# A change to a kernel

A Trainium2 kernel in raw Bass for eight cores. Each change is traced through the code before it is run; then its result is given, and at the end why.

## The inputs

From the reference program:

~~~python
kernel_name = 'mk_macaron_d1_jaxref_1024_81fb5f'
~~~

The reference program's inputs, by name, type and shape, before any split over the cores:

~~~text
L0_attn_u: float32 [8, 2048, 1024]
L0_attn_W_in: float32 [1024, 4384]
L0_attn_conv_w: float32 [2304, 4]
L0_attn_conv_b: float32 [2304]
L0_attn_dt_bias: float32 [32]
L0_attn_A_log: float32 [32]
L0_attn_norm_w: float32 [2048]
L0_attn_norm_b: float32 [2048]
L0_attn_W_out: float32 [2048, 1024]
L0_ffn_qweights: int32 [6, 1024, 1024]
L0_ffn_scales: float32 [6, 1024, 64]
L0_ffn_biases: float32 [6, 1024]
L0_ffn_lora_a: float32 [6, 32, 1024]
L0_ffn_lora_b: float32 [6, 1024, 32]
L0_ffn_ln_gamma: float32 [3, 1024]
L0_ffn_ln_beta: float32 [3, 1024]
~~~

## The kernel

This version passes the check below. Parts that the changes do not touch are left out, as marked.

~~~python
import numpy as np
import ml_dtypes
import concourse.bass as bass
import concourse.mybir as mybir
from concourse.bass_utils import run_bass_kernel_spmd
from concourse.alu_op_type import AluOpType
from contextlib import ExitStack
F32 = mybir.dt.float32
BF16 = mybir.dt.bfloat16
I32 = mybir.dt.int32
AF = mybir.ActivationFunctionType
OP = AluOpType
T = 2048
D = 1024
DI = 2048
DPROJ = 4384
# ... lines 17 to 23 stand in the diff
        "lsqm", "mu", "m2", "lvar", "lln", "lr", "nmr", "ha", "hw", "x1", "xst0", "xst1",
        "xst2", "l1mm", "l2mm", "yev", "ysq", "ystat", "yln", "yr", "ynm", "g", "res",
        "phase", "mconst", "mprep", "alx", "winc", "wi0", "wi1", "wi2", "wi3", "wi4", "wo0",
        "wo1", "xo0", "xo1", "xo2", "ost0", "ost1", "ost2", "projmm", "evac", "halo", "csil",
# ... lines 28 to 34 stand in the diff
    nc = bass.Bass("TRN2", target_bir_lowering=False)
    st = ExitStack()
    def din(name, shape, dt=F32):
        return nc.dram_tensor(name, shape, dt, kind="ExternalInput").ap()
# ... lines 39 to 53 left out
    cbias = din("cbias", [128, 18])
    dtb = din("dtb", [128, 1])
    alog = din("alog", [128, 1])
    identb = din("identb", [128, 128], BF16)
    trimask = din("trimask", [128, 128], BF16)
    mneg = din("mneg", [128, 512], BF16)
    onesbf = din("onesbf", [128, 128], BF16)
    onesf = din("onesf", [128, 128])
    i96 = din("i96", [96, 64], BF16)
    eind = din("eind", [96, 32 * 128], BF16)
    qind = din("qind", [12, 512], BF16)
    out_t = nc.dram_tensor("out", [D, T], F32, kind="ExternalOutput").ap()
    wdq = nc.dram_tensor("wdq", [6, D, D], BF16, kind="Internal").ap()
# ... lines 67 to 70 left out
    s = {n: st.enter_context(nc.semaphore(n)) for n in SEMS}
    def sb(stk, name, shape, dt=F32):
        return stk.enter_context(nc.sbuf_tensor(name, shape, dt))
    hb = sb(st, "hb", [128, 8 * T], BF16)
    onesb_sb = sb(st, "onesb_sb", [128, 128], BF16)
    bc_sb = sb(st, "bc_sb", [128, 48])
    lnw_sb = sb(st, "lnw_sb", [128, 24])
# ... lines 78 to 101 stand in the diff
        bnm = sb(fst, "bnm", [128, 3])
        evm_sb = sb(fst, "evm_sb", [128, 1])
        lbs = sb(fst, "lbs", [128, 4])
        rs = sb(fst, "rs", [128, 2])
        nwc_sb = sb(fst, "nwc_sb", [128, 16])
# ... lines 107 to 119 left out
        return (la_sb if och % 2 == 0 else lb_sb)[:]
# ... lines 121 to 138 stand in the diff
        bfm = sb(mst, "bfm", [128, 512], BF16)
        cfm = sb(mst, "cfm", [128, 2 * 512], BF16)
        btm = sb(mst, "btm", [128, 512], BF16)
        gms = sb(mst, "gms", [128, 2 * 512], BF16)
# ... lines 143 to 149 stand in the diff
        dtt = sb(mst, "dtt", [128, 128])
        dgt = sb(mst, "dgt", [128, 2 * 256])
        expa = sb(mst, "expa", [128, 3 * 512], BF16)
# ... lines 153 to 170 stand in the diff
            return [[] for _ in range(16)]
# ... lines 172 to 234 left out
    MIXORDER = mixer_order()
    UPOS = {u: i for i, u in enumerate(MIXORDER)}
    WORDER = [u for u in MIXORDER if u[0] in ("dt", "in", "z")]
    WPOS = {u: i for i, u in enumerate(WORDER)}
# ... lines 239 to 276 left out
    def hchunk(dc, t):
        return hb[:, dc * T + t * 512: dc * T + (t + 1) * 512]
    def ychunk(n, dc):
# ... lines 280 to 298 stand in the diff
            e.wait_ge(s["wb"], (0, 10, 16, 20, 48)[L])
        for dc in range(8):
            mm = e.matmul(out=bank(5), lhsT=onesb_sb[:], rhs=hchunk(dc, t),
                          start=dc == 0, stop=dc == 7)
        mm.then_inc(s["lsum"], 1)
        for dc in range(8):
            if dc % 4 == 0:
                e.wait_ge(s["xsq"], 2 * L + 1 + dc // 4)
            mm = e.matmul(out=bank(6), lhsT=onesb_sb[:], rhs=lsq[:, dc * 512:(dc + 1) * 512],
                          start=dc == 0, stop=dc == 7)
        mm.then_inc(s["lsqm"], 1)
    def pe_deq(e, k):
        w, dc = k // 8, k % 8
# ... lines 312 to 339 left out
        for dc in range(8):
# ... lines 341 to 363 left out
    def pe_linear(e, call, which, n):
# ... lines 365 to 375 left out
        for och in range(8):
# ... lines 377 to 379 left out
            for dc in range(8):
# ... lines 381 to 387 stand in the diff
            if which == 1 and call == 0 and n < 10 and och % 2 == 1:
# ... lines 389 to 404 left out
    def pe_ffn(e, call):
        if call == 0:
            e.wait_ge(s["c_small"], 16 * 8)
            e.wait_ge(s["bsp"], 4)
            for i in range(3):
# ... lines 410 to 423 stand in the diff
            return
# ... lines 425 to 427 left out
        elif kind == "in":
# ... lines 429 to 454 left out
        for dc in range(8):
# ... lines 456 to 503 left out
    def pe_xp(e, t, j):
# ... lines 505 to 507 left out
        src = xslot(t * 18 + 2 + j)
        for q in range(4):
            mm = e.transpose(out=ubank16(u)[:, q * 128:(q + 1) * 128],
                             in_=src[:, q * 128:(q + 1) * 128], identity=idb_sb[:])
        mm.then_inc(s["xpmm"], 1)
    def pe_decay(e, t, j):
        for h in (2 * j, 2 * j + 1):
            k = t * 32 + h
# ... lines 516 to 521 stand in the diff
            e.matmul(out=bank(4 + h % 2), lhsT=elhs[0:108, h * 128:(h + 1) * 128],
                     rhs=third(arhs, t)[0:108, :], start=False, stop=True).then_inc(s["emm"], 1)
    def pe_off(e, t, j):
# ... lines 525 to 527 left out
        if j == 0:
            e.wait_ge(s["sbc"], 16 * t + 16)
# ... lines 530 to 581 left out
    def pe_out(e, t, och):
# ... lines 583 to 585 left out
        for j in range(16):
# ... lines 587 to 589 left out
            if och == 0:
                e.wait_ge(s["yg"], t * 16 + j + 1)
            mm = e.matmul(out=ubank(u),
                          lhsT=wohalf(i)[:, j % 8 * 128:(j % 8 + 1) * 128],
                          rhs=yb[:, j * 512:(j + 1) * 512], start=j == 0, stop=j == 15)
            if j % 8 == 7:
# ... lines 596 to 607 stand in the diff
        pe_proj(e, ("dt", 1, 0))
# ... lines 609 to 615 left out
        for t in range(-1, 4):
# ... lines 617 to 647 left out
            if n < 4:
# ... lines 649 to 655 left out
                if n < 3:
# ... lines 657 to 667 stand in the diff
            e.tensor_copy(out=htile(L % 4, h),
                          in_=xhalf(j).rearrange("p (c t) -> p c t", c=4)).then_inc(s["xbc"], 1)
    def dve_ln_mid(e, L):
        e.wait_ge(s["lsum"], L + 1)
        e.tensor_scalar(out=mu_sb[:], in0=bank(5), scalar1=-1.0 / D, scalar2=None,
                        op0=OP.mult).then_inc(s["mu"], 1)
        e.wait_ge(s["lsqm"], L + 1)
        e.wait_ge(s["m2"], L + 1)
        e.scalar_tensor_tensor(out=v_sb[:], in0=bank(6), scalar=1.0 / D, in1=v_sb[:],
                               op0=OP.mult, op1=OP.subtract).then_inc(s["lvar"], 1)
    def dve_ln_scale(e, L, h):
        if h == 0:
            e.wait_ge(s["lr"], L + 1)
# ... lines 681 to 687 stand in the diff
    def dve_ln_shift(e, L, h):
        e.wait_ge(s["nmr"], L + 1)
        e.wait_ge(s["ha"], 2 * L + h + 1)
        a = e.tensor_tensor(out=htile(L % 4, h), in0=htile(L % 4, h),
                            in1=nmr_sb[:].unsqueeze(1).to_broadcast([128, 4, 512]), op=OP.add)
        if h == 1:
            a.then_inc(s["hw"], 1)
    def dve_ln_apply(e, L):
        for h in range(2):
            dve_ln_scale(e, L, h)
        for h in range(2):
            dve_ln_shift(e, L, h)
# ... lines 700 to 721 left out
    def dve_deq(e, k):
        w, dc = k // 8, k % 8
# ... lines 724 to 735 left out
        if even:
            e.tensor_scalar(out=nm[:], in0=rs[:, 0:1], scalar1=rs[:, 1:2], scalar2=-1.0 / D,
                            op0=OP.add, op1=OP.mult).then_inc(s["nm"], 1)
            e.wait_ge(s["nm"], (w // 2) * 8 + dc + 1)
        e.wait_ge(s["lomm"], k + 1)
        if w >= 4 and dc == 0:
            e.wait_ge(s["l1mm" if w == 4 else "l2mm"], 32)
            e.wait_ge(s["wdqst%d" % (w % 4)], 128)
# ... lines 744 to 755 stand in the diff
        e.wait_ge(s["wb"], 48)
        e.wait_ge(s["spl"], 30)
        e.tensor_copy(out=nwb.rearrange("p (j m) -> p j m", j=16),
                      in_=nwc_sb[:].unsqueeze(2).to_broadcast([128, 16, 128])
                      ).then_inc(s["nwp"], 1)
# ... lines 761 to 783 left out
    def dve_norm(e, N, h):
        e.wait_ge(s["yr"], N + 1)
        e.tensor_tensor(out=yhalf(N, h).rearrange("p (c t) -> p c t", c=4),
                        in0=yhalf(N, h).rearrange("p (c t) -> p c t", c=4),
                        in1=yr_sb[:].unsqueeze(1).to_broadcast([128, 4, 512]),
                        op=OP.mult).then_inc(s["ynm"], 1)
    def dve_res(e, call, n, och):
# ... lines 791 to 793 left out
        e.wait_ge(s["l2mm"], N * 8 + och + 1)
        e.scalar_tensor_tensor(out=hchunk(och, t), in0=bank(G % 3),
                               scalar=bc_sb[:, w * 8 + och:w * 8 + och + 1],
# ... lines 797 to 803 stand in the diff
                                   in0=htile(t, h), scalar=0.5,
                                   in1=xhalf(j).rearrange("p (c t) -> p c t", c=4),
                                   op0=OP.mult, op1=OP.add).then_inc(s["x1"], 1)
# ... lines 807 to 819 stand in the diff
        e.tensor_copy(out=bsp_sb[:, 0:48], in_=bc_sb[:]).then_inc(s["bsp"], 1)
        e.wait_ge(s["bsp"], 1)
        e.tensor_tensor(out=mu_sb[:, 0:48], in0=bc_sb[:], in1=bsp_sb[:, 0:48],
                        op=OP.subtract).then_inc(s["bsp"], 1)
        e.wait_ge(s["bsp"], 2)
        e.tensor_copy(out=bsp_sb[:, 48:96], in_=mu_sb[:, 0:48]).then_inc(s["bsp"], 1)
# ... lines 826 to 857 left out
    def dve_ffn(e, call):
        L0 = call * 8
# ... lines 860 to 872 stand in the diff
        for which, n in PHASES:
            N = call * 12 + n
# ... lines 875 to 886 stand in the diff
# ... lines 887 to 897 left out
                if call == 0 and n >= 10:
# ... lines 899 to 905 stand in the diff
                dve_ln_mid(e, n - 5)
            if n == 11:
                dve_hook(e, call, 2)
            for och in range(8):
# ... lines 910 to 920 left out
                if och == 4:
# ... lines 922 to 925 left out
                    if n < 2:
                        dve_ln_mid(e, L0 + 2 + n)
                    if call == 0 and n == 11:
# ... lines 929 to 940 stand in the diff
            e.wait_ge(s["adt"], t + 1)
            if t:
                e.wait_ge(s["expa"], t)
                e.wait_ge(s["spa"], 6 * t)
        e.tensor_tensor_scan(out=acum[:, q * 128:(q + 1) * 128], data0=onesf_sb[:],
                             data1=dta[:, q * 128:(q + 1) * 128], initial=0.0,
                             op0=OP.mult, op1=OP.add).then_inc(s["scan"], 1)
# ... lines 948 to 999 left out
    def dve_yo(e, t, j):
# ... lines 1001 to 1003 left out
        e.tensor_tensor(out=half(yos, k), in0=bank(7), in1=half(eas, k),
                        op=OP.mult).then_inc(s["yo"], 1)
    def dve_y(e, t, j):
        k = t * 16 + j
        e.wait_ge(s["ydmm"], k + 1)
        e.wait_ge(s["yo"], k + 1)
        e.tensor_tensor(out=half(yts, k), in0=bank(6), in1=half(yos, k),
                        op=OP.add).then_inc(s["ya"], 1)
        e.wait_ge(s["ya"], k + 1)
# ... lines 1013 to 1018 stand in the diff
        e.wait_ge(s["gsq"], t + 1)
        e.wait_ge(s["gm2"], t + 1)
        e.scalar_tensor_tensor(out=gvar[:], in0=ubank(("sq", t, 0)), scalar=1.0 / DI,
                               in1=gvar[:], op0=OP.mult, op1=OP.subtract).then_inc(s["gvar"], 1)
    def dve_sadd(e, t, q):
        for i in range(4):
            k = (t * 4 + q) * 4 + i
            e.wait_ge(s["stmm"], k + 1)
# ... lines 1027 to 1030 left out
    def dve_out(e, t, och):
        o = t * 8 + och
        x = xr[:, (o % 3) * 512:(o % 3) * 512 + 512]
        e.wait_ge(s["omm"], 2 * o + 2)
        e.wait_ge(s["xo%d" % (o % 3)], 16 * (o // 3 + 1))
        e.wait_ge(s["grr"], t + 1)
        e.tensor_tensor(out=ubank(("o", t, och)), in0=ubank(("o", t, och)), in1=grr[:],
                        op=OP.mult).then_inc(s["oscl"], 1)
        e.wait_ge(s["oscl"], o + 1)
        e.scalar_tensor_tensor(out=x, in0=ubank(("o", t, och)), scalar=bw_sb[:, och:och + 1],
                               in1=x, op0=OP.add, op1=OP.add).then_inc(s["oadd"], 1)
# ... lines 1042 to 1053 stand in the diff
        dve_silu(e, 0, 1)
        dve_tok(e, 0)
        dve_gmask(e, 0)
        for j in range(16):
            if j >= 1:
# ... lines 1059 to 1066 stand in the diff
            if t >= 0:
# ... lines 1068 to 1089 left out
            if n < 4:
                for kind, tt, i in loop2_units(t):
                    if kind == "st":
                        dve_sadd(e, n, i)
                    elif kind == "o":
                        dve_out(e, t, i)
# ... lines 1096 to 1108 stand in the diff
        e.wait_ge(s["mu"], L + 1)
        e.activation(out=v_sb[:], in_=mu_sb[:], func=AF.Square).then_inc(s["m2"], 1)
        e.wait_ge(s["lvar"], L + 1)
        e.activation(out=v_sb[:], in_=v_sb[:], func=AF.Ln, bias=eps_sb[:],
                     scale=1.0).then_inc(s["lln"], 1)
        e.wait_ge(s["lln"], L + 1)
        if L:
            e.wait_ge(s["hw"], L)
        e.activation(out=lr_sb[:], in_=v_sb[:], func=AF.Exp, scale=-0.5).then_inc(s["lr"], 1)
# ... lines 1118 to 1136 left out
        for dc in range(8):
# ... lines 1138 to 1148 left out
    def act_ffn(e, call):
        L0 = call * 8
        if call == 0:
            for dst, src in ((onesb_sb[:], onesbf), (sel_sb[:], seld), (bc_sb[:], biasc),
                             (lnw_sb[:], lnw3), (lnb_sb[:], lnb3), (evm_sb[:], evm),
                             (nwc_sb[:], nwc), (nbc_sb[:], nbc)):
                e.dma_start(out=dst, in_=src).then_inc(s["c_small"], 16)
            e.dma_start(out=la_f[:, 0:D], in_=lar[:, 0:D]).then_inc(s["c_la"], 16)
# ... lines 1157 to 1165 stand in the diff
                if n == 0:
                    act_ln_sq(e, L0 + 1)
# ... lines 1168 to 1183 left out
            if call == 0 and n in (9, 10):
                act_ln_r(e, n - 5)
            if call == 0 and n >= 9:
                act_wout(e, (2, 5, 7)[n - 9])
            if call == 0 and n == 10:
# ... lines 1189 to 1194 stand in the diff
                act_ln_sq(e, 6)
# ... lines 1196 to 1204 stand in the diff
        if U >= 3:
# ... lines 1206 to 1279 left out
    def act_gr(e, t):
        e.wait_ge(s["gvar"], t + 1)
        e.activation(out=gvar[:], in_=gvar[:], func=AF.Ln, bias=eps_sb[:], scale=1.0
                     ).then_inc(s["gln"], 1)
        e.wait_ge(s["gln"], t + 1)
        if t:
            e.wait_ge(s["oscl"], 8 * t)
        e.activation(out=grr[:], in_=gvar[:], func=AF.Exp, scale=-0.5).then_inc(s["grr"], 1)
    def act_sbc(e, t, q):
        for i in range(4):
            if t * 4 + q:
# ... lines 1291 to 1302 stand in the diff
        act_dt(e, 0)
        act_zsil(e, 0, 0)
# ... lines 1305 to 1310 stand in the diff
        act_dg(e, 0)
        act_bt(e, 0)
        act_dt_raw(e, 1)
# ... lines 1314 to 1322 stand in the diff
            n = t + 1
# ... lines 1324 to 1350 left out
                        act_zsil(e, n, j)
# ... lines 1352 to 1357 stand in the diff
                        act_zsil(e, n, i)
                    elif kind == "st" and i < 3:
# ... lines 1360 to 1362 left out
    def pool_wout(e, och):
        e.wait_ge(s["wocc"], och + 1)
# ... lines 1365 to 1393 stand in the diff
            e.wait_ge(s["winc"], 16 * 53)
# ... lines 1395 to 1414 left out
            e.tensor_copy(out=dsp[0:96, :], in_=dtr[0:96, :]).then_inc(s["sdp"], 1)
# ... lines 1416 to 1420 left out
            e.tensor_copy(out=dsp[32:64, :], in_=dtr[32:64, :]).then_inc(s["sdp"], 1)
            e.wait_ge(s["sdp"], 5 * t + 3)
            e.tensor_copy(out=dsp[64:96, :], in_=dtr[64:96, :]).then_inc(s["sdp"], 1)
# ... lines 1424 to 1476 left out
    def pool_sgm(e, t, q):
        for i in range(4):
            k = (4 * t + q) * 4 + i
            e.wait_ge(s["sbc"], k + 1)
            if k >= 4:
                e.wait_ge(s["sadd"], k - 3)
            d0 = (t % 2) * 256 + 128 + q * 32 + i * 8
            st = state[:, i * 512:(i + 1) * 512].rearrange("p (h v) -> p h v", h=8)
            e.tensor_tensor(out=st, in0=st,
                            in1=dgt[:, d0:d0 + 8].unsqueeze(2).to_broadcast([128, 8, 64]),
                            op=OP.mult).then_inc(s["sgm"], 1)
    def pool_xr(e, o):
# ... lines 1489 to 1500 stand in the diff
        o = t * 8 + och
        e.wait_ge(s["oadd"], o + 1)
# ... lines 1503 to 1516 stand in the diff
        for j in range(16):
# ... lines 1518 to 1544 left out
        for r in range(3):
            e.wait_ge(s["ost%d" % r], 16 * (11 if r < 2 else 10))
    def sp_x(e, call, j):
        i = j - (0, 16)[call]
        if j >= 3:
# ... lines 1550 to 1558 stand in the diff
                    in_=xdram(src, (i % 8) // 2, i % 2)).then_inc(s["xl%d" % (j % 3)], 16)
# ... lines 1560 to 1566 left out
        w, dc = k // 8, k % 8
# ... lines 1568 to 1571 left out
    def sp_w(e, w):
# ... lines 1573 to 1579 stand in the diff
            e.wait_ge(s["wb"], 48)
        if och >= 2:
            e.wait_ge(s["wocen"], och - 1)
            sp_wstore(e, och - 2)
        e.dma_start(out=wo_f(och), in_=woutp[och]).then_inc(s["wof%d" % (och % 2)], 16)
    def sp_wstore(e, och):
        e.wait_ge(s["wocen"], och + 1)
        e.dma_start(out=woutb[och], in_=wo_n(och)).then_inc(s["wost%d" % (och % 2)], 16)
    def sp_ffn(e, call):
        if call == 0:
            sp_scale(e, 0)
            sp_x(e, 0, 0)
            sp_x(e, 0, 1)
            for k in range(48):
# ... lines 1594 to 1612 stand in the diff
                            ("w", 6), ("w", 7), ("x", 15)):
                if kind == "w":
                    sp_wload(e, i)
                else:
# ... lines 1617 to 1630 stand in the diff
    def sp_wi(e, u):
# ... lines 1632 to 1637 stand in the diff
            U = u[1] * 18 + u[2]
            if U >= 3:
                e.wait_ge(s["cvmm"], U - 2)
            e.dma_start(out=dslot(U), in_=cdgb[u[2]]).then_inc(s["cdl%d" % (U % 3)], 16)
    def sp_wo(e, u):
        o = u[1] * 8 + u[2]
# ... lines 1644 to 1662 stand in the diff
    with nc.Block() as block:
# ... lines 1664 to 1672 stand in the diff
            dve_ffn(e, 0)
            stage_end(e, 1)
            dve_mixer(e)
            stage_end(e, 2)
# ... lines 1677 to 1700 left out
def host_inputs(inputs):
# ... lines 1702 to 1755 left out
    dtb = np.tile(dt_bias.reshape(32, 1), (4, 1))
    alog = np.tile(a_log.reshape(32, 1), (4, 1))
    identb = np.eye(128, dtype=ml_dtypes.bfloat16)
    tri = np.triu(np.ones((128, 128), np.float32)).astype(ml_dtypes.bfloat16)
    mneg = np.tile((np.triu(np.ones((128, 128), np.float32)) - 1.0) * 30000.0, (1, 4))
    mneg = mneg.astype(ml_dtypes.bfloat16)
    onesbf = np.ones((128, 128), dtype=ml_dtypes.bfloat16)
    onesf = np.ones((128, 128), np.float32)
    e3 = np.tile(np.eye(32, dtype=np.float32), (3, 1))
    i96 = np.concatenate([e3, -e3], axis=1).astype(ml_dtypes.bfloat16)
    eind = np.repeat(e3, 128, axis=1).astype(ml_dtypes.bfloat16)
    qind = -np.repeat(np.repeat(np.eye(4, dtype=np.float32), 3, axis=0), 128, axis=1)
    qind = qind.astype(ml_dtypes.bfloat16)
# ... lines 1769 to 1778 left out
def kernel(**inputs):
    in_maps = host_inputs(inputs)
    nc = build_program()
    res = run_bass_kernel_spmd(nc, in_maps, core_ids=list(range(8)))
    out = np.stack([np.asarray(r["out"]).T for r in res.results])
    return out.astype(np.float32)
~~~

## The check

Each version is built for the chip and then run in the instruction-level simulator with its race detector on. The run must end, and the outputs must be finite and agree with the reference within bounds. A version can fail by a data race, a semaphore race, a deadlock, NaN or inf, wrong values, a read of memory that it has not written, or a refusal by the build. The simulator fills memory that was never written with NaN and refuses most reads of bytes that still belong to an earlier tile.

## Change 1, to the kernel above

~~~diff
--- before.py
+++ after.py
@@ -17,7 +17,7 @@
 EPS = 1e-5
 NWI = 5
 NWO = 5
-NMCONST = 16 * 12
+NMCONST = 16 * 8
 SEMS = ("c_small", "c_la", "c_lb", "lab", "bsp", "bmm", "bmean", "bc", "sst", "spl", "q0",
         "q1", "q2", "q3", "scmm", "lomm", "tA", "nm", "wb", "wdqst0", "wdqst1", "wdqst2",
         "wdqst3", "wl0", "wl1", "wl2", "wl3", "xl0", "xl1", "xl2", "xbc", "xsq", "lsum",
@@ -28,7 +28,7 @@
         "dtrd", "dtx", "dtf", "adt", "scan", "expa", "sdp", "spa", "elhs", "tokmm", "dg",
         "dtt", "btmm", "btc", "gmm", "gmk", "xpmm", "xdt", "xdec", "sbc", "sgm", "stmm",
         "sadd", "zsil", "emm", "expe", "em", "offmm", "eamm", "eac", "yo", "ydmm", "ya",
-        "yg", "ysqz", "gsum", "gsq", "gm2", "gvar", "gln", "grr", "omm", "oadd", "xlast", "xlst", "nwp",
+        "yg", "ysqz", "gsum", "gsq", "gm2", "gvar", "gln", "grr", "omm", "oadd", "mrows", "mset", "x2", "xlast", "xlst", "nwp",
         "nbs", "wof0", "wof1", "wocc", "wosc", "womm", "wocen", "wost0", "wost1", "oscl",
         "asp0", "asp1", "cvmm", "xbs", "cdl0", "cdl1", "cdl2", "wo2", "wo3", "wo4")
 def build_program():
@@ -78,24 +78,33 @@
     lnb_sb = sb(st, "lnb_sb", [128, 24])
     eps_sb = sb(st, "eps_sb", [128, 1])
     bw_sb = sb(st, "bw_sb", [128, 8])
+    idb_sb = sb(st, "idb_sb", [128, 128], BF16)
+    tri_sb = sb(st, "tri_sb", [128, 128], BF16)
+    mneg_sb = sb(st, "mneg_sb", [128, 512], BF16)
+    onesf_sb = sb(st, "onesf_sb", [128, 128])
+    i96_sb = sb(st, "i96_sb", [128, 64], BF16)
+    cbh = sb(st, "cbh", [128, 18])
+    dtb_sb = sb(st, "dtb_sb", [128, 1])
+    alog_sb = sb(st, "alog_sb", [128, 1])
+    nega = sb(st, "nega", [128, 2])
     ps = st.enter_context(nc.psum_tensor("ps", [128, 4096], F32))
     with ExitStack() as fst:
         wbuf = sb(fst, "wbuf", [128, 4 * 8 * D], BF16)
+        lsq = sb(fst, "lsq", [128, 8 * 512], BF16)
+        mu_sb = sb(fst, "mu_sb", [128, 512])
+        v_sb = sb(fst, "v_sb", [128, 512])
+        lr_sb = sb(fst, "lr_sb", [128, 512], BF16)
+        nmr_sb = sb(fst, "nmr_sb", [128, 512], BF16)
+        yv_sb = sb(fst, "yv_sb", [128, 512])
+        xh = sb(fst, "xh", [128, 3 * 4 * 512])
         ybuf = sb(fst, "ybuf", [128, 2 * 8 * 512], BF16)
         sqb = sb(fst, "sqb", [128, 8 * 512], BF16)
-        lsq = sb(fst, "lsq", [128, 8 * 512], BF16)
-        xh = sb(fst, "xh", [128, 3 * 4 * 512])
         qi = sb(fst, "qi", [128, 4 * D], I32)
         sstage = sb(fst, "sstage", [128, 2 * D])
         spl = sb(fst, "spl", [128, 2 * 2 * D], BF16)
         la_sb = sb(fst, "la_sb", [128, 2 * D], BF16)
         lb_sb = sb(fst, "lb_sb", [128, 2 * D], BF16)
         sel_sb = sb(fst, "sel_sb", [128, 512], BF16)
-        mu_sb = sb(fst, "mu_sb", [128, 512])
-        v_sb = sb(fst, "v_sb", [128, 512])
-        lr_sb = sb(fst, "lr_sb", [128, 512], BF16)
-        nmr_sb = sb(fst, "nmr_sb", [128, 512], BF16)
-        yv_sb = sb(fst, "yv_sb", [128, 512])
         yr_sb = sb(fst, "yr_sb", [128, 512], BF16)
         bsp_sb = sb(fst, "bsp_sb", [128, 3 * 48], BF16)
         bm_sb = sb(fst, "bm_sb", [128, 24])
@@ -121,18 +130,20 @@
     def bank(i):
         return ps[:, i * 512:(i + 1) * 512]
     with ExitStack() as mst:
+        xdt = sb(mst, "xdt", [128, 4 * DI], BF16)
+        xdec = sb(mst, "xdec", [128, 2 * DI], BF16)
+        state = sb(mst, "state", [128, DI])
         wi = sb(mst, "wi", [128, NWI * 1024], BF16)
+        xb = sb(mst, "xb", [128, 2 * 512])
+        dtr = sb(mst, "dtr", [128, 512])
+        sbf = sb(mst, "sbf", [128, 4 * DI], BF16)
+        yb = sb(mst, "yb", [128, 16 * 512], BF16)
         wo = sb(mst, "wo", [128, NWO * 1024], BF16)
         zs = sb(mst, "zs", [128, 19 * 512], BF16)
-        yb = sb(mst, "yb", [128, 16 * 512], BF16)
-        xdt = sb(mst, "xdt", [128, 4 * DI], BF16)
-        xdec = sb(mst, "xdec", [128, 2 * DI], BF16)
-        sbf = sb(mst, "sbf", [128, 4 * DI], BF16)
-        state = sb(mst, "state", [128, DI])
         eb = sb(mst, "eb", [128, 2 * 1024], BF16)
+        xr = sb(mst, "xr", [128, 3 * 512])
         pre = sb(mst, "pre", [128, 3 * 516], BF16)
         cd = sb(mst, "cd", [128, 3 * 512], BF16)
-        xb = sb(mst, "xb", [128, 2 * 512])
         th = sb(mst, "th", [128, 2 * 512])
         xf = sb(mst, "xf", [128, 4 * 512], BF16)
         hal = sb(mst, "hal", [128, 18 * 4], BF16)
@@ -143,7 +154,6 @@
         elhs = sb(mst, "elhs", [128, 32 * 128], BF16)
         arhs = sb(mst, "arhs", [128, 3 * 512], BF16)
         dta = sb(mst, "dta", [128, 512])
-        dtr = sb(mst, "dtr", [128, 512])
         acum = sb(mst, "acum", [128, 512])
         dsp = sb(mst, "dsp", [128, 512], BF16)
         ende = sb(mst, "ende", [128, 512], BF16)
@@ -153,18 +163,8 @@
         eas = sb(mst, "eas", [128, 2 * 512], BF16)
         yos = sb(mst, "yos", [128, 2 * 512], BF16)
         yts = sb(mst, "yts", [128, 2 * 512], BF16)
-        xr = sb(mst, "xr", [128, 3 * 512])
         gvar = sb(mst, "gvar", [128, 512])
         grr = sb(mst, "grr", [128, 512])
-        idb_sb = sb(mst, "idb_sb", [128, 128], BF16)
-        tri_sb = sb(mst, "tri_sb", [128, 128], BF16)
-        mneg_sb = sb(mst, "mneg_sb", [128, 512], BF16)
-        onesf_sb = sb(mst, "onesf_sb", [128, 128])
-        i96_sb = sb(mst, "i96_sb", [128, 64], BF16)
-        cbh = sb(mst, "cbh", [128, 18])
-        dtb_sb = sb(mst, "dtb_sb", [128, 1])
-        alog_sb = sb(mst, "alog_sb", [128, 1])
-        nega = sb(mst, "nega", [128, 2])
     def loop1_units(t):
         n = t + 1
         if n > 3:
@@ -280,19 +280,26 @@
         return ybuf[:, (n % 2) * 4096 + dc * 512:(n % 2) * 4096 + (dc + 1) * 512]
     def yhalf(n, h):
         return ybuf[:, (n % 2) * 4096 + h * 2048:(n % 2) * 4096 + (h + 1) * 2048]
-    def wtile(w, dc):
-        return wbuf[:, (w % 4) * 8192 + dc * D:(w % 4) * 8192 + (dc + 1) * D]
+    def wtile(call, w, dc):
+        i = (w + 2 * call) % 4
+        return wbuf[:, i * 8192 + dc * D:i * 8192 + (dc + 1) * D]
     def xhalf(j):
         return xh[:, (j % 3) * 2048:(j % 3 + 1) * 2048]
     def xdram(src, t, h):
         return src.rearrange("(c p) t -> p c t", p=128)[:, 4 * h:4 * h + 4, t * 512:(t + 1) * 512]
     def stores_on_slot(j):
-        base = 8 if j < 16 else 24
-        earlier = len([i for i in range(8, 16) if i % 3 == j % 3]) if base == 24 else 0
-        return earlier + len([i for i in range(base, j + 1) if i % 3 == j % 3])
+        return len([i for i in range(8, j + 1) if i % 3 == j % 3])
+    def ln_in(e, L, h):
+        if L < 8:
+            e.wait_ge(s["xbc"], 2 * L + h + 1)
+        else:
+            e.wait_ge(s["x2"], 8 * (L - 8) + 4 * h + 4)
     def pe_ln(e, L):
         t = L % 4
-        e.wait_ge(s["xbc"], 2 * L + 2)
+        ln_in(e, L, 1)
+        if L == 8:
+            e.wait_ge(s["expe"], 128)
+            e.wait_ge(s["ya"], 64)
         if L:
             e.wait_ge(s["lvar"], L)
         if 1 <= L <= 4:
@@ -381,7 +388,7 @@
                 if which == 2 and och == 0:
                     e.wait_ge(s["g"], N * 8 + dc + 1)
                 mm = e.matmul(out=bank(G % 3),
-                              lhsT=wtile(w, dc)[:, och * 128:och * 128 + 128],
+                              lhsT=wtile(call, w, dc)[:, och * 128:och * 128 + 128],
                               rhs=hchunk(dc, t) if which == 1 else ychunk(n, dc),
                               start=dc == 0, stop=dc == 7)
             mm.then_inc(s["l1mm" if which == 1 else "l2mm"], 1)
@@ -410,14 +417,11 @@
                 mm = e.matmul(out=bank(7)[:, 0:48], lhsT=onesb_sb[:],
                               rhs=bsp_sb[:, i * 48:(i + 1) * 48], start=i == 0, stop=i == 2)
             mm.then_inc(s["bmm"], 1)
-        pe_ln(e, call * 8)
-        if call == 0:
+            pe_ln(e, 0)
             for k in range(8):
                 pe_deq(e, k)
         for which, n in PHASES:
             pe_linear(e, call, which, n)
-        if call == 0:
-            pe_ln(e, 7)
     def pe_unit_free(e, u):
         k = UPOS[u]
         if k < 4:
@@ -516,6 +520,7 @@
             if k >= 2:
                 e.wait_ge(s["expe"], k - 1)
             if h == 0:
+                e.wait_ge(s["mrows"], 64)
                 e.wait_ge(s["elhs"], 64 * (t + 1))
                 e.wait_ge(s["sadd"], 16 * (t + 1))
             e.matmul(out=bank(4 + h % 2), lhsT=idb_sb[:], rhs=mneg_sb[:], start=True, stop=False)
@@ -596,12 +601,16 @@
                 mm.then_inc(s["omm"], 1)
     def pe_mixer(e):
         e.wait_ge(s["mconst"], NMCONST)
+        e.wait_ge(s["res"], 96)
+        e.wait_ge(s["wocen"], 8)
+        e.wait_ge(s["hw"], 6)
         for u in (("dt", 0, 0), ("in", 0, 0), ("in", 0, 1), ("z", 0, 0), ("z", 0, 1)):
             pe_proj(e, u)
         pe_conv(e, 0, 0)
         pe_conv(e, 0, 1)
         for j in range(2, 6):
             pe_proj(e, ("z", 0, j))
+        pe_ln(e, 7)
         pe_tok(e, 0)
         pe_bt(e, 0)
         pe_G(e, 0)
@@ -657,11 +666,13 @@
                     pe_tok(e, n + 1)
             else:
                 for och in range(8):
+                    if och == 2:
+                        pe_ln(e, 8)
                     pe_out(e, t, och)
     def dve_cast(e, L):
         for h in range(2):
             j = 2 * L + h
-            if L < 4 or L >= 8:
+            if L < 4:
                 e.wait_ge(s["xl%d" % (j % 3)], 16 * (j // 3 + 1))
             else:
                 e.wait_ge(s["x1"], 2 * (L - 4) + h + 1)
@@ -681,7 +692,7 @@
             e.wait_ge(s["mu"], L + 1)
             e.tensor_tensor(out=nmr_sb[:], in0=mu_sb[:], in1=lr_sb[:],
                             op=OP.mult).then_inc(s["nmr"], 1)
-        e.wait_ge(s["xbc"], 2 * L + h + 1)
+        ln_in(e, L, h)
         e.tensor_tensor(out=htile(L % 4, h), in0=htile(L % 4, h),
                         in1=lr_sb[:].unsqueeze(1).to_broadcast([128, 4, 512]),
                         op=OP.mult).then_inc(s["ha"], 1)
@@ -744,12 +755,12 @@
         for h in range(2):
             if even:
                 a = e.scalar_tensor_tensor(
-                    out=wtile(w, dc)[:, h * 512:h * 512 + 512],
+                    out=wtile(0, w, dc)[:, h * 512:h * 512 + 512],
                     in0=qf[:, q0 + h * 512:q0 + h * 512 + 512], scalar=nm[:],
                     in1=bank(5 + h), op0=OP.add, op1=OP.add)
             else:
                 a = e.tensor_tensor(
-                    out=wtile(w, dc)[:, h * 512:h * 512 + 512],
+                    out=wtile(0, w, dc)[:, h * 512:h * 512 + 512],
                     in0=qf[:, q0 + h * 512:q0 + h * 512 + 512], in1=bank(5 + h), op=OP.add)
         a.then_inc(s["wb"], 1)
     def dve_wprep(e):
@@ -797,7 +808,7 @@
                                in1=hchunk(och, t), op0=OP.add, op1=OP.add).then_inc(s["res"], 1)
     def dve_hook(e, call, t):
         for h in range(2):
-            j = (8, 24)[call] + 2 * t + h
+            j = (8, 16)[call] + 2 * t + h
             e.wait_ge(s["xl%d" % (j % 3)], 16 * (j // 3 + 1))
             e.wait_ge(s["res"], (call * 12 + 8 + t) * 8 + 4 * h + 4)
             e.scalar_tensor_tensor(out=xhalf(j).rearrange("p (c t) -> p c t", c=4),
@@ -807,13 +818,19 @@
         if call == 0:
             dve_cast(e, 4 + t)
     def dve_hook_chunk(e, och):
-        j = 30 + och // 4
+        j = 22 + och // 4
         x = xhalf(j)[:, (och % 4) * 512:(och % 4) * 512 + 512]
         if och % 4 == 0:
             e.wait_ge(s["xl%d" % (j % 3)], 16 * (j // 3 + 1))
         e.wait_ge(s["res"], 23 * 8 + och + 1)
         e.scalar_tensor_tensor(out=x, in0=hchunk(och, 3), scalar=0.5, in1=x,
                                op0=OP.mult, op1=OP.add).then_inc(s["xlast"], 1)
+    def dve_mprep(e):
+        e.wait_ge(s["mconst"], NMCONST)
+        e.tensor_scalar(out=cbh[:], in0=cbh[:], scalar1=0.5, scalar2=None, op0=OP.mult)
+        e.wait_ge(s["alx"], 1)
+        e.tensor_scalar(out=nega[:, 1:2], in0=nega[:, 0:1], scalar1=-1.0, scalar2=None,
+                        op0=OP.mult).then_inc(s["mprep"], 1)
     def dve_prep(e):
         e.memset(ap=eps_sb[:], constant=float(EPS))
         e.wait_ge(s["c_small"], 16 * 8)
@@ -860,13 +877,11 @@
         if call == 0:
             dve_split(e, 0)
             dve_prep(e)
-        dve_cast(e, L0)
-        dve_ln_mid(e, L0)
-        if call == 0:
+            dve_cast(e, 0)
+            dve_ln_mid(e, 0)
             dve_deq(e, 0)
             dve_deq(e, 1)
-        dve_ln_apply(e, L0)
-        if call == 0:
+            dve_ln_apply(e, 0)
             for k in range(2, 8):
                 dve_deq(e, k)
             dve_split(e, 1)
@@ -875,12 +890,13 @@
             if which == 1:
                 k0 = 8 + 4 * n
                 if call == 0 and n == 10:
+                    dve_mprep(e)
                     dve_wprep(e)
                 if n >= 10:
                     dve_hook(e, call, n - 10)
                     if call == 0:
                         dve_wout(e, (0, 3)[n - 10])
-                if n == 0:
+                if n == 0 and call == 0:
                     dve_cast(e, L0 + 1)
                 if call == 0 and n == 1:
                     dve_split(e, 2)
@@ -899,7 +915,7 @@
                     dve_wout(e, (1, 4)[n - 10])
                 dve_sq(e, N, 1)
                 continue
-            if n < 2:
+            if n < 2 and call == 0:
                 dve_cast(e, L0 + 2 + n)
             late = call == 0 and n in (9, 10)
             if late:
@@ -929,12 +945,7 @@
                         dve_ln_mid(e, 6)
                 if och == 6 and n < 2:
                     dve_ln_apply(e, L0 + 2 + n)
-        if call == 0:
-            dve_ln_apply(e, 6)
-            dve_hook(e, 0, 3)
-            dve_ln_mid(e, 7)
-            dve_ln_apply(e, 7)
-        else:
+        if call == 1:
             dve_hook_chunk(e, 7)
     def dve_scan(e, t, q):
         if q == 0:
@@ -1013,6 +1024,9 @@
         e.wait_ge(s["zsil"], k + 1)
         if t:
             e.wait_ge(s["omm"], 16 * t)
+        if k == 0:
+            for i in range(13, 16):
+                e.wait_ge(s["xst%d" % (i % 3)], 16 * stores_on_slot(i))
         e.tensor_tensor(out=yb[:, j * 512:(j + 1) * 512], in0=half(yts, k),
                         in1=zslot(t, j), op=OP.mult).then_inc(s["yg"], 1)
     def dve_gvar(e, t):
@@ -1042,12 +1056,8 @@
     def dve_mixer(e):
         e.memset(ap=state[:], constant=0.0)
         e.memset(ap=hal[:], constant=0.0)
-        e.memset(ap=expa[:], constant=0.0)
-        e.wait_ge(s["mconst"], NMCONST)
-        e.tensor_scalar(out=cbh[:], in0=cbh[:], scalar1=0.5, scalar2=None, op0=OP.mult)
-        e.wait_ge(s["alx"], 1)
-        e.tensor_scalar(out=nega[:, 1:2], in0=nega[:, 0:1], scalar1=-1.0, scalar2=None,
-                        op0=OP.mult).then_inc(s["mprep"], 1)
+        e.memset(ap=expa[:], constant=0.0).then_inc(s["mset"], 1)
+        dve_hook(e, 0, 3)
         for q in range(4):
             dve_scan(e, 0, q)
         dve_silu(e, 0, 0)
@@ -1059,8 +1069,18 @@
                 dve_silu(e, 0, 1 + j)
             if j >= 3:
                 dve_xdt(e, 0, j - 3)
-            if 8 <= j < 12:
-                dve_scan(e, 1, j - 8)
+            if j == 0:
+                dve_ln_mid(e, 7)
+            if 1 <= j < 3:
+                dve_ln_scale(e, 6, j - 1)
+            if 3 <= j < 5:
+                dve_ln_shift(e, 6, j - 3)
+            if 5 <= j < 7:
+                dve_ln_scale(e, 7, j - 5)
+            if 7 <= j < 9:
+                dve_ln_shift(e, 7, j - 7)
+            if 9 <= j < 13:
+                dve_scan(e, 1, j - 9)
         dve_silu(e, 0, 17)
         for t in range(-1, 4):
             n = t + 1
@@ -1096,13 +1116,21 @@
             else:
                 for och in range(8):
                     dve_out(e, t, och)
+                    if och == 1:
+                        dve_ln_mid(e, 8)
+                    if 3 <= och < 5:
+                        dve_ln_scale(e, 8, och - 3)
+                    if 5 <= och < 7:
+                        dve_ln_shift(e, 8, och - 5)
             if n < 3:
                 dve_tok(e, n + 1)
     def act_ln_sq(e, L):
         for h in range(2):
-            e.wait_ge(s["xbc"], 2 * L + h + 1)
+            ln_in(e, L, h)
             if L:
                 e.wait_ge(s["lsqm"], L)
+            if L == 8:
+                e.wait_ge(s["offmm"], 64)
             e.activation(out=lsq[:, h * 2048:(h + 1) * 2048].rearrange("p (c t) -> p c t", c=4),
                          in_=htile(L % 4, h), func=AF.Square).then_inc(s["xsq"], 1)
     def act_ln_r(e, L):
@@ -1157,9 +1185,8 @@
             e.dma_start(out=lb_f[:, 0:D], in_=lbr[:, 0:D]).then_inc(s["c_lb"], 16)
             e.dma_start(out=la_f[0:64, D:2 * D], in_=lar[0:64, D:2 * D]).then_inc(s["c_la"], 16)
             e.dma_start(out=lb_f[0:64, D:2 * D], in_=lbr[0:64, D:2 * D]).then_inc(s["c_lb"], 16)
-        act_ln_sq(e, L0)
-        act_ln_r(e, L0)
-        if call == 0:
+            act_ln_sq(e, 0)
+            act_ln_r(e, 0)
             e.wait_ge(s["bc"], 1)
         for which, n in PHASES:
             if which == 1:
@@ -1189,6 +1216,9 @@
                 act_wout(e, 6)
             if n < 11:
                 act_r(e, call * 12 + n + 1)
+            if call == 0 and n == 6:
+                e.wait_ge(s["mconst"], NMCONST)
+                e.activation(out=nega[:, 0:1], in_=alog_sb[:], func=AF.Exp).then_inc(s["alx"], 1)
             if n < 2:
                 act_ln_r(e, L0 + 2 + n)
             if call == 0 and n == 11:
@@ -1196,9 +1226,6 @@
                 act_ln_r(e, 6)
             if n < 11:
                 act_gelu(e, call, n + 1)
-        if call == 0:
-            act_ln_sq(e, 7)
-            act_ln_r(e, 7)
     def act_pre(e, t, u):
         U = t * 18 + u
         e.wait_ge(s["projmm"], WPOS[("in", t, u)] + 1)
@@ -1291,12 +1318,11 @@
                 e.wait_ge(s["sadd"], (t * 4 + q) * 4 - 3 + i)
             if t:
                 e.wait_ge(s["offmm"], 16 * t)
+            if t * 4 + q == 0:
+                e.wait_ge(s["hw"], 8)
             e.copy(out=sbf[:, q * DI + i * 512:q * DI + (i + 1) * 512],
                    in_=state[:, i * 512:(i + 1) * 512]).then_inc(s["sbc"], 1)
     def act_mixer(e):
-        e.wait_ge(s["mconst"], NMCONST)
-        e.activation(out=nega[:, 0:1], in_=alog_sb[:], func=AF.Exp).then_inc(s["alx"], 1)
-        e.wait_ge(s["mprep"], 1)
         act_dt_raw(e, 0)
         act_pre(e, 0, 0)
         act_pre(e, 0, 1)
@@ -1305,6 +1331,7 @@
         act_zsil(e, 0, 1)
         act_conv(e, 0, 0)
         act_conv(e, 0, 1)
+        act_ln_sq(e, 7)
         for j in range(2, 6):
             act_zsil(e, 0, j)
         act_expa(e, 0)
@@ -1314,9 +1341,11 @@
         act_dt(e, 1)
         for j in range(16):
             act_pre(e, 0, 2 + j)
+            if j == 0:
+                act_ln_r(e, 7)
             if j >= 1:
                 act_conv(e, 0, 1 + j)
-            if j == 13:
+            if j == 14:
                 act_expa(e, 1)
         act_conv(e, 0, 17)
         for t in range(-1, 4):
@@ -1352,6 +1381,9 @@
             if t >= 0:
                 act_gm2(e, t)
                 act_gr(e, t)
+            if t == 3:
+                act_ln_sq(e, 8)
+                act_ln_r(e, 8)
             if n < 4:
                 for kind, tt, i in loop2_units(t):
                     if kind == "z":
@@ -1365,29 +1397,31 @@
         w = wo_f(och).rearrange("p (j m) -> p j m", j=16)
         e.tensor_tensor(out=w, in0=w, in1=nwc_sb[:].unsqueeze(2).to_broadcast([128, 16, 128]),
                         op=OP.mult).then_inc(s["wosc"], 1)
+    def pool_hook(e, call, i):
+        j = (8, 16)[call] + i
+        e.wait_ge(s["x1"], call * 8 + i + 1)
+        e.dma_start(out=xdram(out_t, i // 2, i % 2),
+                    in_=xhalf(j).rearrange("p (c t) -> p c t", c=4)
+                    ).then_inc(s["xst%d" % (j % 3)], 16)
     def pool_ffn(e, call):
         if call == 0:
             for k in range(48):
                 w, dc = k // 8, k % 8
                 e.wait_ge(s["wb"], k + 1)
                 e.dma_start(out=wdq[w, dc * 128:(dc + 1) * 128, :],
-                            in_=wtile(w, dc)).then_inc(s["wdqst%d" % (w % 4)], 16)
+                            in_=wtile(0, w, dc)).then_inc(s["wdqst%d" % (w % 4)], 16)
                 if k >= 13:
                     e.dma_start(out=winb[k - 13], in_=winp[k - 13]).then_inc(s["winc"], 16)
                 if k >= 30:
                     e.dma_start(out=cdgb[k - 30], in_=cdg[k - 30]).then_inc(s["winc"], 16)
-        for i in range((8, 6)[call]):
+        for i in range(6):
             if call == 0:
-                for och in ((0, 1), (2,), (3,), (4,), (5, 6), (7,), (), ())[i]:
+                for och in ((0, 1), (2,), (3,), (4,), (5, 6), (7,))[i]:
                     pool_wout(e, och)
-            j = (8, 24)[call] + i
-            e.wait_ge(s["x1"], call * 8 + i + 1)
-            e.dma_start(out=xdram(out_t, i // 2, i % 2),
-                        in_=xhalf(j).rearrange("p (c t) -> p c t", c=4)
-                        ).then_inc(s["xst%d" % (j % 3)], 16)
-        last = (15, 29)[call]
-        for j in range(last - 2, last + 1):
-            e.wait_ge(s["xst%d" % (j % 3)], 16 * stores_on_slot(j))
+            pool_hook(e, call, i)
+        if call == 1:
+            for j in range(19, 22):
+                e.wait_ge(s["xst%d" % (j % 3)], 16 * stores_on_slot(j))
         if call == 0:
             for q in range(4):
                 e.wait_ge(s["wdqst%d" % q], 128 * (1 + (q < 2)))
@@ -1489,12 +1523,19 @@
         t, och = o // 8, o % 8
         if o >= 3:
             e.wait_ge(s["ost%d" % (o % 3)], 16 * (o // 3))
+            e.wait_ge(s["x2"], o - 2)
+        if o == 0:
+            for i in range(13, 16):
+                e.wait_ge(s["xst%d" % (i % 3)], 16 * stores_on_slot(i))
         e.dma_start(out=xr[:, (o % 3) * 512:(o % 3) * 512 + 512],
                     in_=out_t[och * 128:(och + 1) * 128, t * 512:(t + 1) * 512]
                     ).then_inc(s["xo%d" % (o % 3)], 16)
     def pool_out(e, t, och):
         pool_store(e, t, och)
         o = t * 8 + och
+        e.wait_ge(s["projmm"], WPOS[("z", t, 15)] + 1)
+        e.tensor_copy(out=hchunk(och, t), in_=xr[:, (o % 3) * 512:(o % 3) * 512 + 512]
+                      ).then_inc(s["x2"], 1)
         if 1 <= o < 30:
             pool_xr(e, o + 2)
     def pool_store(e, t, och):
@@ -1503,14 +1544,15 @@
         e.dma_start(out=out_t[och * 128:(och + 1) * 128, t * 512:(t + 1) * 512],
                     in_=xr[:, (o % 3) * 512:(o % 3) * 512 + 512]).then_inc(s["ost%d" % (o % 3)], 16)
     def pool_mixer(e):
+        pool_hook(e, 0, 6)
+        pool_hook(e, 0, 7)
+        e.wait_ge(s["mset"], 1)
         pool_conv(e, 0, 0)
         pool_conv(e, 0, 1)
-        e.wait_ge(s["mprep"], 1)
         for part in range(3):
             pool_dt(e, 0, part, 1)
         pool_acum(e, 0, 0, 1)
         pool_acum(e, 0, 1, 1)
-        e.wait_ge(s["mconst"], NMCONST)
         pool_elhs(e, 0)
         for o in range(3):
             pool_xr(e, o)
@@ -1550,9 +1592,7 @@
             p = j - 3
             if p < 16:
                 e.wait_ge(s["xbc"], p + 1)
-            elif p < 24:
-                e.wait_ge(s["xbc"], p + 1)
-            if 8 <= p < 16 or p >= 24:
+            if p >= 8:
                 e.wait_ge(s["xst%d" % (p % 3)], 16 * stores_on_slot(p))
         src = xin if call == 0 else out_t
         e.dma_start(out=xhalf(j).rearrange("p (c t) -> p c t", c=4),
@@ -1573,7 +1613,7 @@
         if w >= 4:
             e.wait_ge(s["l1mm" if w == 4 else "l2mm"], 96 + 32)
         for dc in range(8):
-            e.dma_start(out=wtile(w, dc), in_=wdq[w, dc * 128:(dc + 1) * 128, :]
+            e.dma_start(out=wtile(1, w, dc), in_=wdq[w, dc * 128:(dc + 1) * 128, :]
                         ).then_inc(s["wl%d" % (w % 4)], 16)
     def sp_wload(e, och):
         if och == 0:
@@ -1594,19 +1634,19 @@
                 sp_q(e, k)
                 if k in (4, 6, 9, 10, 13, 15):
                     sp_x(e, 0, {4: 2, 6: 3, 9: 4, 10: 5, 13: 6, 15: 7}[k])
+                if k == 20:
+                    for dst, src in ((idb_sb[:], identb), (tri_sb[:], trimask),
+                                     (mneg_sb[:], mneg), (onesf_sb[:], onesf),
+                                     (i96_sb[0:96, :], i96), (cbh[:], cbias), (dtb_sb[:], dtb),
+                                     (alog_sb[:], alog)):
+                        e.dma_start(out=dst, in_=src).then_inc(s["mconst"], 16)
                 if k in (7, 12, 18, 26, 34):
                     sp_scale(e, {7: 1, 12: 2, 18: 3, 26: 4, 34: 5}[k])
         else:
-            sp_x(e, 1, 16)
-            sp_x(e, 1, 17)
-            sp_w(e, 0)
-            sp_x(e, 1, 18)
-            sp_x(e, 1, 19)
-            sp_w(e, 1)
-            for j in range(20, 24):
-                sp_x(e, 1, j)
-            for w in range(2, 6):
+            for w in range(4, 6):
                 sp_w(e, w)
+            for r in range(3):
+                e.wait_ge(s["ost%d" % r], 16 * (11 if r < 2 else 10))
         if call == 0:
             for kind, i in (("w", 0), ("w", 1), ("x", 8), ("x", 9), ("x", 10), ("w", 2), ("w", 3),
                             ("x", 11), ("x", 12), ("w", 4), ("x", 13), ("w", 5), ("x", 14),
@@ -1617,14 +1657,16 @@
                     sp_x(e, 0, i)
             sp_wstore(e, 6)
             sp_wstore(e, 7)
+            for u in WORDER[:NWI]:
+                sp_wi(e, u)
             e.wait_ge(s["wost0"], 64)
             e.wait_ge(s["wost1"], 64)
         else:
             for i in range(8):
-                sp_x(e, 1, 24 + i)
+                sp_x(e, 1, 16 + i)
             for och in range(8):
                 e.wait_ge(s["xlast"], och + 1)
-                x = xhalf(30 + och // 4)[:, (och % 4) * 512:(och % 4) * 512 + 512]
+                x = xhalf(22 + och // 4)[:, (och % 4) * 512:(och % 4) * 512 + 512]
                 e.dma_start(out=out_t[och * 128:(och + 1) * 128, 3 * 512:4 * 512],
                             in_=x).then_inc(s["xlst"], 16)
             e.wait_ge(s["xlst"], 128)
@@ -1632,6 +1674,10 @@
         k = WPOS[u]
         if k >= NWI:
             e.wait_ge(s["projmm"], k - NWI + 1)
+        if k == 0:
+            e.wait_ge(s["winc"], 16 * 53)
+            e.wait_ge(s["l2mm"], 64)
+            e.wait_ge(s["wdqst3"], 128)
         e.dma_start(out=wi[:, (k % NWI) * 1024:(k % NWI + 1) * 1024],
                     in_=winb[wrow(u)]).then_inc(s["wi%d" % (k % NWI)], 16)
         if u[0] == "in":
@@ -1644,19 +1690,31 @@
         for i in (2 * o, 2 * o + 1):
             if i >= NWO:
                 e.wait_ge(s["omm"], i - NWO + 1)
+            if i == 0:
+                for k in range(13, 16):
+                    e.wait_ge(s["xst%d" % (k % 3)], 16 * stores_on_slot(k))
             e.dma_start(out=wohalf(i), in_=woutb[u[2]][:, (i % 2) * 1024:(i % 2 + 1) * 1024]
                         ).then_inc(s["wo%d" % (i % NWO)], 16)
     def sp_mixer(e):
-        for dst, src in ((idb_sb[:], identb), (tri_sb[:], trimask), (mneg_sb[:], mneg), (onesf_sb[:], onesf),
-                         (i96_sb[0:96, :], i96), (elhs[0:96, :], eind),
-                         (arhs[96:108, 0:512], qind), (arhs[96:108, 512:1024], qind),
-                         (arhs[96:108, 1024:1536], qind), (cbh[:], cbias), (dtb_sb[:], dtb), (alog_sb[:], alog)):
-            e.dma_start(out=dst, in_=src).then_inc(s["mconst"], 16)
+        for dst, src in ((elhs[0:96, :], eind), (arhs[96:108, 0:512], qind),
+                         (arhs[96:108, 512:1024], qind), (arhs[96:108, 1024:1536], qind)):
+            e.dma_start(out=dst, in_=src).then_inc(s["mrows"], 16)
         for u in MIXORDER:
-            if u[0] in ("dt", "in", "z"):
+            if u in WORDER[NWI:]:
                 sp_wi(e, u)
             elif u[0] == "o":
                 sp_wo(e, u)
+        e.wait_ge(s["projmm"], len(WORDER))
+        e.wait_ge(s["stmm"], 64)
+        e.wait_ge(s["sadd"], 64)
+        e.wait_ge(s["sbc"], 64)
+        e.wait_ge(s["csil"], 72)
+        e.wait_ge(s["sdp"], 20)
+        sp_w(e, 0)
+        sp_w(e, 1)
+        e.wait_ge(s["ydmm"], 64)
+        sp_w(e, 2)
+        sp_w(e, 3)
     def stage_end(e, k):
         e.drain().then_inc(s["phase"], 1)
         e.wait_ge(s["phase"], 5 * k)
@@ -1664,9 +1722,10 @@
         @block.tensor
         def _(e):
             pe_ffn(e, 0)
-            stage_end(e, 1)
+            e.drain().then_inc(s["phase"], 1)
             pe_mixer(e)
-            stage_end(e, 2)
+            e.drain().then_inc(s["phase"], 1)
+            e.wait_ge(s["oadd"], 32)
             pe_ffn(e, 1)
         @block.vector
         def _(e):
~~~

### Trace

1. The hunks in order.
- NMCONST goes from 16*12 to 16*8; new semaphores mrows, mset and x2.
- Nine constants move from mst to permanent SBUF.
- fst is reordered: lsq, mu, v, lr, nmr, yv and xh follow wbuf.
- mst is reordered: xdt, xdec, state, wi, xb, dtr, sbf, yb, wo, zs, eb, xr.
- wtile gains `(w + 2 * call) % 4`; stores_on_slot changes and ln_in is new.
- LN 7 moves into the mixer, LN 8 into its last tile; hook 3 and its stores move into the mixer.
- The xst waits at the end of Pool's FFN remain for call 1 only.
- SP prefetches wi in its FFN and loads weights 0..3 at the end of the mixer.
- PE drops its phase waits.

2. Constants. sp_ffn issues eight transfers on mconst: idb, tri, mneg, onesf, i96, cbh, dtb, alog. 8*16 = 128 = NMCONST. The four others go to mrows, 64, and pe_decay waits for 64 at each h == 0. cbh and nega are permanent, so dve_mprep may write them during the FFN. This closes.

3. Phase. PE increments without waiting, and again after pe_mixer. Could its second increment satisfy another engine's wait for 5? pe_mixer cannot finish without DVE, ACT, Pool and SP mixer work, and each of those follows its own wait for 5. The second increment is therefore later, and this closes.

4. Space and overlay, in bytes from the common base of fst and mst.
- fst: wbuf 4*8*1024*2 = 65536, four slots of 16384. lsq 65536..73728, mu ..75776, v ..77824, lr ..78848, nmr ..79872, yv ..81920, xh 81920..106496 in three slots of 8192, then ybuf 106496..122880.
- mst: xdt 4*2048*2 = 16384, so 0..16384. xdec ..24576, state ..32768, wi 10240 ..43008, xb ..47104, dtr ..49152, sbf 16384 ..65536, yb 16384 ..81920, wo ..92160, zs 19456 ..111616, eb ..115712, xr ..121856.
So xdt is wbuf slot 0, xdec+state slot 1, wi+xb+dtr slot 2 and sbf slot 3. yb exactly covers lsq..yv. wo and the start of zs cover xh.

5. The wi prefetch lands in slot 2, which holds w2 in call 0. sp_wi at k == 0 waits `winc` 16*53, `l2mm` 64 and `wdqst3` 128. Is Pool's store of w2 from slot 2 finished? That store counts on wdqst2, and wdqst3 counts only w3. The Trainium skill's DMA page says that completion is not FIFO per issuing engine, so a later DMA's completion need not show an earlier one complete. The printed lines give no wait on wdqst2 before wi is written; a left-out one in SP's path cannot be excluded. A possible race.

6. zs against xh. The store of j = 13 reads xh slot 1, 90112..98304. pool_hook(e, 0, 5) issues it, and the removed `for j in range(last - 2, last + 1)` waits no longer cover it in call 0. zs starts at 92160, so early z tiles fall inside that range if zslot counts from 0 (its definition is left out). The new waits for xst 13..15 stand in dve_y, pool_xr and sp_wo; none is printed before act_zsil(e, 0, 0). Another possible race.

7. LN 7 in the mixer writes lsq, mu, v, lr and nmr, all bytes of yb. First yb write: dve_y, k == 0. It comes after DVE's dve_ln_shift(7) in DVE order, whose inputs wait on the chain xsq, lsqm, lr, nmr. act_sbc additionally waits hw 8. So LN 7 is finished before yb is written, and this closes.

8. LN 8 in the last tile. ACT's printed block is `if t == 3: act_ln_sq(e, 8)`, right after act_gr(e, 3). The waits are ln_in(8, h), i.e. x2 >= 4 and x2 >= 8, plus lsqm 8 and `offmm` 64. x2 counts Pool copies from o = 0, so 8 is reached by tile 0's outputs, three tiles earlier. offmm 64 is reached before the last y work of tile 3. None of these waits follows pe_out(3, *).
The write is `lsq[:, h * 2048:(h + 1) * 2048]`: for h = 0 bytes 65536..69632, for h = 1 69632..73728. Those are yb columns 0..4095, tiles j = 0..7 of the gated output.

9. The reader: pe_out(e, 3, och) does `rhs=yb[:, j * 512:(j + 1) * 512]` for j = 0..15 at every och from 0 to 7. On PE, pe_ln(e, 8) stands only before och == 2, so six output chunks read yb after it. pe_ln(8) even waits xsq, that is, for ACT's lsq writes, before och 2. Could ACT be held until och 7? That would need omm 64, and pe_ln(8) cannot pass without xsq, so on every completing schedule lsq is written before pe_out(3, 2) reads yb. The first two chunks, och 0 and 1, have no wait toward ACT either: act_gr waits gvar, oscl 24 and gln, not omm of tile 3. Those reads and ACT's writes are unordered.
The offmm guard protects sbf, but sbf lies in slot 3, not under lsq.

10. Weight reload. sp_w(e, 1) in call 1 writes wtile(1, 1): slot (1+2)%4 = 3, bytes 49152..65536, which is sbf. Preceding waits: projmm, stmm 64, sadd 64, sbc 64, csil 72, sdp 20. pe_off of tile 3 still reads sbf afterwards, and offmm or ydmm is waited only before sp_w(e, 2). sbc 64 only says that ACT's copies into sbf have finished. These too are unordered: a DMA write against PE reads.

11. Remaining places. Pool's `tensor_copy` into hchunk reads and writes SBUF, legal for that engine, after oadd through pool_store and after the projections of the tile; the later pool_xr waits x2 o-2. That closes. LN 8 uses banks 5 and 6, and pe_ln(8) waits expe 128 and ya 64, which cover their earlier readers.

12. Weighing. The overlay sums place lsq on yb and slot 3 on sbf, while the guards match other overlaps. The unordered accesses of step 9 and the write of step 10 are in printed lines, with those of steps 5 and 6 possible earlier. The wrong data would be finite or not, but the race detector meets the unordered pair first. The remaining doubt is the left-out lines that could shift the bases. The forecast is a data race in SBUF.

Verdict before the run: it fails with a data race (chance of passing: 17 in 100).

### Result

The version deadlocked.

~~~text
DeadlockException: Deadlock detected!
simulate(): machine quiescent with 5 timeline(s) still parked — deadlock:
  Core 0: ACT waits for DVE, DVE waits for ACT.
  Core 0: ACT is stuck at I-13697 (EventSemaphore, just before kernel.py:1145): hw (Sem141) is 6 and must be >= 7. DVE I-11004 (TensorTensor, kernel.py:702) would add 1, but comes 25 instructions after I-10979, where DVE is stuck; 5 more instructions would add to it.
  Core 0: DVE is stuck at I-10979 (EventSemaphore, just before kernel.py:987): xbs (Sem240) is 2 and must be >= 3. ACT I-13706 (Activation, kernel.py:1243) would add 1, but comes 9 instructions after I-13697, where ACT is stuck; 69 more instructions would add to it.
  Core 0: SP is stuck at I-17251 (EventSemaphore, just before kernel.py:1687): cvmm (Sem239) is 3 and must be >= 4. PE I-2966 (Matmult, kernel.py:470) would add 1, but comes 5 instructions after I-2961, where PE is stuck; 68 more instructions would add to it.
  Core 0: PL is stuck at I-16115 (EventSemaphore, just before kernel.py:1432): evac (Sem175) is 3 and must be >= 4. ACT I-13702 (TensorCopy, kernel.py:1235) would add 1, but comes 5 instructions after I-13697, where ACT is stuck; 68 more instructions would add to it.
  Core 0: PE is stuck at I-2961 (EventSemaphore, just before kernel.py:470): evac (Sem175) is 3 and must be >= 4. ACT I-13702 (TensorCopy, kernel.py:1235) would add 1, but comes 5 instructions after I-13697, where ACT is stuck; 68 more instructions would add to it.
~~~

## Trying a fix

ACT is parked inside act_ln_r(e, 7), called at its j == 0, where lr waits hw 7. Only dve_ln_shift(e, 6, 1), at DVE's j == 4, supplies it. DVE is parked at j == 1 on xbs 3, likely in dve_silu(e, 0, 2), whose conversion ACT issues after act_ln_r. SP, Pool and PE queue behind ACT. The new placement of LN 6's scale and shift set this off. It also lets dve_ln_mid(e, 7) overwrite mu_sb before LN 6 forms nmr. Delaying act_ln_r alone would starve DVE of m2, so LN 6 must finish before the loop. Guards misplaced by the same moves are mended too: LN 8 writes lsq over yb while pe_out still reads it (step 9), though its offmm and hw guards fit sbf; for step 6's doubt about zs over xh, ACT gets xst waits as well.

~~~diff
--- before.py
+++ after.py
@@ -137,6 +137,6 @@
         xb = sb(mst, "xb", [128, 2 * 512])
         dtr = sb(mst, "dtr", [128, 512])
+        yb = sb(mst, "yb", [128, 16 * 512], BF16)
         sbf = sb(mst, "sbf", [128, 4 * DI], BF16)
-        yb = sb(mst, "yb", [128, 16 * 512], BF16)
         wo = sb(mst, "wo", [128, NWO * 1024], BF16)
         zs = sb(mst, "zs", [128, 19 * 512], BF16)
@@ -1059,4 +1059,5 @@
         e.memset(ap=expa[:], constant=0.0).then_inc(s["mset"], 1)
         dve_hook(e, 0, 3)
+        dve_ln_apply(e, 6)
         for q in range(4):
             dve_scan(e, 0, q)
@@ -1072,8 +1073,4 @@
             if j == 0:
                 dve_ln_mid(e, 7)
-            if 1 <= j < 3:
-                dve_ln_scale(e, 6, j - 1)
-            if 3 <= j < 5:
-                dve_ln_shift(e, 6, j - 3)
             if 5 <= j < 7:
                 dve_ln_scale(e, 7, j - 5)
@@ -1324,4 +1321,6 @@
                    in_=state[:, i * 512:(i + 1) * 512]).then_inc(s["sbc"], 1)
     def act_mixer(e):
+        for i in range(13, 16):
+            e.wait_ge(s["xst%d" % (i % 3)], 16 * stores_on_slot(i))
         act_dt_raw(e, 0)
         act_pre(e, 0, 0)
@@ -1712,4 +1711,5 @@
         e.wait_ge(s["sdp"], 20)
         sp_w(e, 0)
+        e.wait_ge(s["omm"], 64)
         sp_w(e, 1)
         e.wait_ge(s["ydmm"], 64)
~~~

DVE raises hw to 7 before its loop, from lr and mu values made in the FFN, so ACT passes and the xbs chain continues; mu_sb is still LN 6's when nmr is formed. The swap moves equal 16384-byte tensors and shifts no other base. omm 64 then protects yb from weight 1. ACT's new xst waits need only Pool and DVE hooks. Left-out PSUM bank use around LN 7 and LN 8 may still hide a race or a second cycle. Chance of passing: 57 in 100.

The patched version passed the check.

The run confirms that the deadlock is cured and that the patch as a whole passes; the version was not run on a chip. No run tested the swap, the omm 64 wait or ACT's xst waits alone. LN 6 loses its interleaving, and ACT also waits early for stores 14 and 15, though zs never touches 15's slot. In the forecast "need only Pool and DVE hooks" is false: `dve_hook` also waits `xl` from SP's loads.

## Why change 1 failed

The rule comes from the code: a queue runs in program order, so an increment placed behind a wait that depends on what the waiting engine issues after its own wait never comes. Before the change `dve_ln_apply(e, 6)` stood ahead of `dve_hook(e, 0, 3)`, and LN 7 began after it, with no mixer silu or conversion between them. The bodies of `dve_silu` and `act_conv` are left out; that DVE waits for xbs 3 ahead of LN 6's shift, and that ACT would supply it behind the hw wait, is read from the message. The same order kept mu_sb: LN 6's product with lr was formed before the next mean was written.

A second rule, for the late accesses that the first run never reached: a guard protects only the bytes whose readers come before the increment that it waits for. `offmm` 64 and `hw` 8 speak of sbf, so sbf must be what shares bytes with LN's buffers. Once yb lies in weight slot 3, reloading that slot must wait for the last output matmul, omm 64; SP's own omm 59 stops short of it. No run tested this part by itself.

A chip would hang as well (not run): these are the kernel's own semaphore waits, and the Trainium skill's page on debugging hangs lists an unsatisfiable set of waits as a cause.

The trace in hindsight. Step 7 went wrong. It followed LN 7 as "the chain xsq, lsqm, lr, nmr" and closed, assuming that lr of LN 7 could be produced. The printed `if L: e.wait_ge(s["hw"], L)` stands before that write. Placing LN 6's shifts in DVE's trips, against ACT's, would have shown the cycle; step 1 did not list LN 6's move at all.

The byte sums of steps 4, 8 and 10 recount correctly. The conflict of steps 8 and 9 follows from them, but lies in tile 3, which the failing run never reached. Step 10 is false: SP issues every `sp_wo` before `sp_w`, and the last one, at i = 63, waits for omm 59, which PE gives in `pe_out(e, 3, 5)`, after its reads of sbf.

Step 5's doubt did not bear out: the patched version keeps the wi prefetch in slot 2 behind `wdqst3` and passed. The stores of w2 and w3 have one shape and one issuing queue, and within a ring a later packet's write comes after an earlier packet's read. Step 6's doubt did not bear out either: ACT had passed `act_zsil(e, 0, 0)` to `act_zsil(e, 0, 5)` before it parked, and the first message names no race there. Step 12 ranked the late races without checking that tile 3 is reached.

To carry over. When a stage's work is moved into another engine-interleaved loop, place every increment it carries on the trip where it now falls, and check each wait for that count in the other engine's trips. Do this before ranking races in later tiles.
